# Pairwise bilinear interactions of 40 embedded fields, then a three-layer tower

A Trainium2 kernel in raw Bass, and a series of changes to it. Each change is traced through the code, then its result is given.

The kernel handles 2048 rows in four chunks of 512, with 40 embedding fields packed two to a tile, so a chunk has 20 tiles. The gpsimd queue gathers embedding rows into slots of `rows`. The tensor engine, or a DMA transpose on the sync queue, turns them for `e_t`, and five tiles of the first chunk are instead looked up by one-hot matmuls from tables staged in `z_t`. For each item in `ITEMS` the tensor engine multiplies by weight columns into a seven-bank PSUM ring, and the vector engine multiplies the result by the partner embeddings. The products are summed into `z_ps` by strip matmuls or into `z_b` by the scalar and vector engines, then pass through `z_t` to the tower's layers. Every queue is written out statically, and named semaphores with computed counts order reads, writes and buffer reuse between the queues.

## The inputs

The reference program's inputs, by name, type and shape:

~~~text
dense_ctx: float32 [2048, 16]
ids: int32 [2048, 40]
tbl_0: float32 [125000, 64]
tbl_1: float32 [125000, 64]
tbl_2: float32 [125000, 64]
tbl_3: float32 [1000, 64]
tbl_4: float32 [1000, 64]
tbl_5: float32 [1250, 64]
tbl_6: float32 [1250, 64]
tbl_7: float32 [12500, 64]
tbl_8: float32 [1250, 64]
tbl_9: float32 [12500, 64]
tbl_10: float32 [1250, 64]
tbl_11: float32 [1250, 64]
tbl_12: float32 [1250, 64]
tbl_13: float32 [1250, 64]
tbl_14: float32 [1000, 64]
tbl_15: float32 [1000, 64]
tbl_16: float32 [12500, 64]
tbl_17: float32 [12500, 64]
tbl_18: float32 [12500, 64]
tbl_19: float32 [1000, 64]
tbl_20: float32 [1250, 64]
tbl_21: float32 [1250, 64]
tbl_22: float32 [12500, 64]
tbl_23: float32 [1250, 64]
tbl_24: float32 [1250, 64]
tbl_25: float32 [1000, 64]
tbl_26: float32 [12500, 64]
tbl_27: float32 [1250, 64]
tbl_28: float32 [1250, 64]
tbl_29: float32 [1000, 64]
tbl_30: float32 [1000, 64]
tbl_31: float32 [1000, 64]
tbl_32: float32 [1000, 64]
tbl_33: float32 [1000, 64]
tbl_34: float32 [1250, 64]
tbl_35: float32 [1250, 64]
tbl_36: float32 [1000, 64]
tbl_37: float32 [1000, 64]
tbl_38: float32 [1250, 64]
tbl_39: float32 [1000, 64]
W_top1: float32 [796, 512]
b_top1: float32 [512]
W_top2: float32 [512, 256]
b_top2: float32 [256]
W_top3: float32 [256, 1]
L0_rec_param: float32 [64, 780, 64]
~~~

## The kernel

This version passes the check below.

~~~python
from contextlib import ExitStack
import concourse.bass as bass
from concourse import mybir
F32 = mybir.dt.float32
I32 = mybir.dt.int32
U16 = mybir.dt.uint16
ALU = mybir.AluOpType
ACT = mybir.ActivationFunctionType
AX = mybir.AxisListType
P = 128
E = 64
FIELDS = 40
BATCH = 2048
DENSE = 16
H1, H2 = 512, 256
TILES = FIELDS // 2
NB = 512
CHUNKS = BATCH // NB
BT = NB // P
FIXED = 4
ONE_HOT = (4, 5, 6, 7, 8)
APART = [(m, k) for m in range(FIXED, TILES) for k in range(FIXED, m + m % 2)]
INSIDE = [(m, k) for m in range(FIXED) for k in range(m + m % 2)]
ACROSS = [(m, k) for m in ONE_HOT for k in range(FIXED)]
UNITS = APART + INSIDE + ACROSS
BLOCKS = [(u, jj) for u, (m, k) in enumerate(UNITS) for jj in ((0, 1) if k < m else (0,))]
BLOCKS_OF = [[b for b, (v, _) in enumerate(BLOCKS) if v == u] for u in range(len(UNITS))]
WIDES = [(m, t) for m in range(FIXED, TILES) for t in range(BT)]
NW = BT * (TILES - FIXED)
WIDE_PAIRS = 4 * FIXED
ALL_TILES = CHUNKS * TILES
IDX = FIELDS * BT
PIECE = 6
W_SLOTS = 6
G_SLOTS = 3
PLANE_SLOTS = 2
RING = 7
PROD_SLOTS = 12
WIDE_SLOTS = 4
REDUCE_LAG = 4
COLS = 4
SUMS = 2 * COLS
Z_FIRSTS = [[0, 8, 16, 24, 30, 38]] + [[0, 7, 13, 19, 25, 33]] * (CHUNKS - 1)
ZS = [len(first) - 1 for first in Z_FIRSTS]
PARTS = 2
ZT = 7
Z_SLOTS = ZT + 3
DENSE_TILE = (3, 3, 3, 3)
DENSE_PART = DENSE // COLS
DENSE_AT = [[32 * i + 2 * SUMS // COLS * (first[t + 1] - first[t]) for i in range(COLS)]
            for first, t in zip(Z_FIRSTS, DENSE_TILE)]
SMALL = (3, 4, 14, 15, 19, 25, 29, 30, 31, 32)
OTHERS = [f for f in range(FIELDS) if f not in SMALL]
FIELD_AT = OTHERS[:2 * ONE_HOT[0]] + list(SMALL) + OTHERS[2 * ONE_HOT[0]:]
HOT_P, HOT_J, HOT_SPLIT = 125, 8, 112
HOT_AT = {0: (4, 5), 2: (6,), 10: (7,), 21: (8,)}
FIRST_TILES = [4, 5, 0, 6, 1, 7, 2, 8, 3]
IDX_AFTER = 0
KH1, KH2 = H1 // P, H2 // P
STEPS = KH1 + KH2 + 1
FIRST_TURNED = 9
TURN_AHEAD = 16
TILE_AHEAD = [26, 32, 29, 7, 15, 6, 2, 7, 8, 6, 9, 10, 12, 11, 5, 7, 20, 2, 22, 25]
STEP_AT = [None, [17, 24, 42, 50, 62, 66, 87], [36, 55, 90, 105, 128, 141, 167], [36, 55, 91, 105, 128, 141, 167]]
TURN_LAG = 11
GROUP_LAG = ([7, 2, 8, 6, 7, 3, 5, 7, 5, 7, 4, 4, 4, 4, 5, 5, 9, 5, 5, 5, 6, 6, 5, 7, 6, 6, 6, 7, 8, 8, 7, 7, 7, 7, 7, 8, 6, 7], [7, 6, 5, 3, 7, 5, 5, 8, 7, 6, 6, 6, 4, 4, 4, 6, 6, 5, 4, 6, 6, 7, 8, 8, 7, 6, 6, 5, 5, 3, 3, 3, 7])
BEHIND_LAST = 8
VECTOR_SUMS = [None, [3, 2, 0, 2, 1, 2, 0], [2, 1, 2, 2, 1, 1, 2], [2, 3, 3, 2, 2, 1, 1]]
VECTOR_TOO = [None, [(20, 60, 4)], [], []]
BY_ROW = [0.2, 0.7, 0, 0]
def pair(i, j):
    return i * FIELDS - i * (i + 1) // 2 + j - i - 1
def order(c):
    units = [("unit", u) for u in range(len(UNITS))]
    wides = [("wide", v) for v in range(len(WIDES))]
    items = []
    if c == 0:
        for n in range(len(FIRST_TILES)):
            items += [item for item in units if set(reads(UNITS[item[1]])) <= set(FIRST_TILES[:n + 1]) and item not in items]
        rest = wides[BT * (ONE_HOT[-1] + 1 - FIXED):]
        late = [item for item in units[:len(APART)] if item not in items]
    else:
        rest = wides
        late = units[len(APART):len(APART) + len(INSIDE)] + units[:len(APART)]
    row_first = [sum(UNITS[u][0] < m for _, u in late) for m in range(TILES + 1)]
    at = 0
    for i, (_, v) in enumerate(rest):
        m, t = WIDES[v]
        evenly = (len(late) - BEHIND_LAST) * i / (len(rest) - 1)
        by_row = row_first[m] + (row_first[m + 1] - row_first[m]) * t / BT
        place = max(at, round(BY_ROW[c] * by_row + (1 - BY_ROW[c]) * evenly))
        items += late[at:place] + [("wide", v)]
        at = place
    return items + late[at:]
def reads(unit):
    m, k = unit
    return (m, k) if k < m else (m, m - 1)
ORDERS = [order(c) for c in range(CHUNKS)]
NI = len(ORDERS[0])
ITEMS = [(c, kind, i) for c in range(CHUNKS) for kind, i in ORDERS[c]]
ALL_ITEMS = len(ITEMS)
PLACE = {item: n for n, item in enumerate(ITEMS)}
UNIT_ORDER = [[i for kind, i in ORDERS[c] if kind == "unit"] for c in range(CHUNKS)]
WIDE_ORDER = [[i for kind, i in ORDERS[c] if kind == "wide"] for c in range(CHUNKS)]
U_NUMBER = {own: n for n, own in enumerate((c, u) for c in range(CHUNKS) for u in UNIT_ORDER[c])}
ALL_UNITS = list(U_NUMBER)
W_NUMBER = {own: n for n, own in enumerate((c, v) for c in range(CHUNKS) for v in WIDE_ORDER[c])}
ALL_WIDES = list(W_NUMBER)
BLOCK_ORDER = [[b for u in UNIT_ORDER[c] for b in BLOCKS_OF[u]] for c in range(CHUNKS)]
GROUPS_IN = [first[-1] for first in Z_FIRSTS]
GROUP_FIRSTS = [[min(SUMS * g, len(BLOCK_ORDER[c])) for g in range(GROUPS_IN[c] + 1)] for c in range(CHUNKS)]
ALL_GROUPS = [(c, g) for c in range(CHUNKS) for g in range(GROUPS_IN[c])]
GROUP_NUMBER = {own: n for n, own in enumerate(ALL_GROUPS)}
def row_of(item):
    _, kind, i = item
    return UNITS[i][0] if kind == "unit" else WIDES[i][0]
def part_of(v):
    m = WIDES[v][0]
    return (m - FIXED) * WIDE_PAIRS // P
FIRST_OF = {}
for _n, _item in enumerate(ITEMS):
    FIRST_OF.setdefault((_item[0], row_of(_item)), _n)
def weight_plan():
    columns, place, pieces, at = [], {}, [], {}
    for c in range(CHUNKS):
        first = True
        for kind, i in ORDERS[c]:
            m = row_of((c, kind, i))
            if kind == "wide" and (c, m) in at:
                place[c, kind, i] = at[c, m]
                pieces[at[c, m][0]][2] = PLACE[c, kind, i]
                continue
            size = 1 if kind == "unit" else FIXED
            if first or pieces[-1][1] + size > PIECE:
                if first and c > 2:
                    start = chunk_start
                elif c > 2:
                    start = pieces[-1][0] + pieces[-1][1]
                else:
                    start = len(columns)
                if first and c == 2:
                    chunk_start = start
                pieces.append([start, 0, 0])
                first = False
            piece = pieces[-1]
            place[c, kind, i] = len(pieces) - 1, piece[1]
            if kind == "wide":
                at[c, m] = place[c, kind, i]
            if c < 3:
                columns += [(m, UNITS[i][1])] if kind == "unit" else [(m, k) for k in range(FIXED)]
            piece[1] += size
            piece[2] = max(piece[2], PLACE[c, kind, i])
    return columns, place, pieces
COLUMNS, WEIGHT_PLACE, PIECES = weight_plan()
MLP_BEHIND = 2 * W_SLOTS
IDX_BEHIND = {c: 2 + W_SLOTS + min(WEIGHT_PLACE[c - 1, kind, i][0] for kind, i in ORDERS[c - 1]) for c in range(2, CHUNKS)}
W1_AGAIN = 1 + W_SLOTS + min(p for p, piece in enumerate(PIECES) if piece[2] >= NI + STEP_AT[1][KH1 - 1])
def through(n):
    return 2 * (n + 1)
def z_row(c, i):
    g = i // SUMS
    t = max(t for t in range(ZS[c]) if Z_FIRSTS[c][t] <= g)
    v = i - SUMS * Z_FIRSTS[c][t]
    return t, 32 * (v % COLS) + 2 * (v // COLS)
def pairs_of(b):
    u, jj = BLOCKS[b]
    m, k = UNITS[u]
    if k < m:
        return [(2 * k + f, 2 * m + jj) for f in range(2)]
    return [(2 * m - 2, 2 * m - 1), (2 * m, 2 * m + 1)]
def last_of_group(group):
    c, g = ALL_GROUPS[group]
    return PLACE[c, "unit", BLOCKS[BLOCK_ORDER[c][GROUP_FIRSTS[c][g + 1] - 1]][0]]
def group_at(group):
    c, g = ALL_GROUPS[group]
    return last_of_group(group) + GROUP_LAG[c > 0][g]
def groups_with(number):
    c, u = ALL_UNITS[number]
    return GROUP_NUMBER[c, BLOCK_ORDER[c].index(BLOCKS_OF[u][-1]) // SUMS] + 1
LAST_WIDE = {}
for _c in range(CHUNKS):
    for _v in WIDE_ORDER[_c]:
        LAST_WIDE[_c, part_of(_v)] = _v
ALL_TURNS = list(dict.fromkeys(sorted(LAST_WIDE, key=lambda own: PLACE[own[0], "wide", LAST_WIDE[own]])))
TURN_NUMBER = {own: n for n, own in enumerate(ALL_TURNS)}
def turn_at(turn):
    c, h = ALL_TURNS[turn]
    return PLACE[c, "wide", LAST_WIDE[c, h]] + TURN_LAG
def by_vector_at_step(c, s):
    n = c * NI + STEP_AT[c][s]
    seen = [v for v in WIDE_ORDER[c] if PLACE[c, "wide", v] < n - 1]
    return seen[-VECTOR_SUMS[c][s]:] if VECTOR_SUMS[c][s] else []
BY_VECTOR = {}
for _c in range(1, CHUNKS):
    for _s in range(STEPS):
        BY_VECTOR.update({(_c, _v): _c * NI + STEP_AT[_c][_s] for _v in by_vector_at_step(_c, _s)})
    _late = 0
    for _i, _v in enumerate(WIDE_ORDER[_c]):
        if (_c, _v) not in BY_VECTOR and any(_a <= PLACE[_c, "wide", _v] - _c * NI < _b and _i % _k == 0 for _a, _b, _k in VECTOR_TOO[_c]):
            BY_VECTOR[_c, _v] = PLACE[_c, "wide", _v] + 2
BY_VECTOR = dict(sorted(BY_VECTOR.items(), key=lambda own: (own[1], PLACE[own[0][0], "wide", own[0][1]])))
BY_VECTOR_AT = {}
for _own, _n in BY_VECTOR.items():
    BY_VECTOR_AT.setdefault(_n, []).append(_own)
def fixed_slot(c):
    return c % 2 * FIXED
def slot_of(tile):
    c, m = divmod(tile, TILES)
    if m < FIXED:
        return fixed_slot(c) + m, c // 2 + 1
    n = c * (TILES - FIXED) + m - FIXED - len(ONE_HOT)
    return 2 * FIXED + n % G_SLOTS, n // G_SLOTS + 1
def stationary(item):
    _, kind, i = item
    m = row_of(item)
    if kind == "unit":
        return reads(UNITS[i])
    return (m,)
def tiles_of(item):
    _, kind, i = item
    return stationary(item) if kind == "unit" else [*range(FIXED), WIDES[i][0]]
def last_reader(c, m):
    return max(PLACE[c, kind, i] for kind, i in ORDERS[c] if m in stationary((c, kind, i)))
def by_dma(tile):
    return tile >= FIRST_TURNED
def prep_wanted(tile):
    c, m = divmod(tile, TILES)
    if c > 0:
        first = min(n for n, item in enumerate(ITEMS) if item[0] == c and max(tiles_of(item)) >= m)
        return max(first - TILE_AHEAD[m], last_reader(c - 1, m) + 5)
    first = min(n for n, item in enumerate(ITEMS[:NI]) if m in tiles_of(item))
    return first if not by_dma(tile) else first - 2 - 3 * (m - ONE_HOT[-1]) // 2
PREP_AT = {}
for _tile in reversed(range(ALL_TILES)):
    PREP_AT[_tile] = prep_wanted(_tile)
    if by_dma(_tile) and _tile + 1 < ALL_TILES:
        PREP_AT[_tile] = min(PREP_AT[_tile], PREP_AT[_tile + 1])
def prep_at(tile):
    return PREP_AT[tile]
TILE_ORDER = FIRST_TILES + list(range(len(FIRST_TILES), ALL_TILES))
T_NUMBER = {tile: n for n, tile in enumerate(TILE_ORDER)}
PE_NUMBER = {tile: n for n, tile in enumerate(t for t in TILE_ORDER if not by_dma(t))}
DMA_TILES = [tile for tile in TILE_ORDER if by_dma(tile)]
DMA_NUMBER = {tile: n for n, tile in enumerate(DMA_TILES)}
GATHERED = [tile for tile in range(ALL_TILES) if tile not in ONE_HOT]
TILES_AT = {}
for _t in TILE_ORDER:
    TILES_AT.setdefault(prep_at(_t), []).append(_t)
STEPS_AT = {(_c + 1) * NI + STEP_AT[_c + 1][_s]: (_c, _s) for _c in range(CHUNKS - 1) for _s in range(STEPS)}
TURNS_AT = {turn_at(_i): _i for _i in range(len(ALL_TURNS))}
Z_ORDER = [item for _, item in sorted(
    [(group_at(GROUP_NUMBER[c, Z_FIRSTS[c][t + 1] - 1]) + 0.5, (c, t)) for c in range(CHUNKS) for t in range(ZS[c])]
    + [(turn_at(i) if turn_at(i) < ALL_ITEMS else 2 * ALL_ITEMS + i, (c, ZT - PARTS + h)) for i, (c, h) in enumerate(ALL_TURNS)])]
Z_NUMBER = {item: n for n, item in enumerate(Z_ORDER)}
def z_all(c):
    return max(Z_NUMBER[c, t] for t in range(ZT)) + 1
def bank_plan():
    takers = []
    for n in range(ALL_ITEMS):
        takers += [("tile", t) for t in TILES_AT.get(n, ()) if not by_dma(t)]
        if n in STEPS_AT:
            c, s = STEPS_AT[n]
            takers.append(("step", c * STEPS + s))
        if n in TURNS_AT:
            takers.append(("turn", TURNS_AT[n]))
        takers += [("item", n)] * 2
    takers.append(("step", (CHUNKS - 1) * STEPS))
    takers += [("turn", i) for i in range(len(ALL_TURNS)) if turn_at(i) >= ALL_ITEMS]
    takers += [("step", (CHUNKS - 1) * STEPS + s) for s in range(1, STEPS)]
    banks, before, owner = {}, {}, [None] * RING
    for i, taker in enumerate(takers):
        banks.setdefault(taker, []).append(i % RING)
        before.setdefault(taker, []).append(owner[i % RING])
        owner[i % RING] = taker
    return banks, before
BANKS, BEFORE = bank_plan()
def tile_waits():
    waits, most = {}, 0
    for n, item in enumerate(ITEMS):
        need = max(T_NUMBER[item[0] * TILES + m] for m in tiles_of(item)) + 1
        if need > most:
            waits[n] = most = need
    return waits
TILE_WAITS = tile_waits()
def bilinear_tower(nc, tables, idx, hot_ids, dense_t, weights, w1z, b1c, w2p, b2c, w3c, out):
    with ExitStack() as ctx:
        def sb(name, shape, dt=F32):
            return ctx.enter_context(nc.sbuf_tensor(name, shape, dt))
        def ps(name, shape):
            return ctx.enter_context(nc.psum_tensor(name, shape, F32))
        def sem(name):
            return ctx.enter_context(nc.semaphore(name))
        idx_now = sb("idx_now", [P, 2, IDX], I32)
        rows = sb("rows", [P, 2 * FIXED + G_SLOTS, BT * 2 * E])
        words = sb("words", [P, 2, BT * P], U16)
        planes = sb("planes", [P, PLANE_SLOTS, 2, NB], U16)
        e_t = sb("e_t", [P, TILES, NB])
        w = sb("w", [P, W_SLOTS, PIECE * P])
        prod = sb("prod", [P, PROD_SLOTS, 2, NB])
        wide_prod = sb("wide_prod", [P, WIDE_SLOTS, 2, NB])
        z_b = sb("z_b", [P, PARTS, BT, P])
        z_t = sb("z_t", [P, Z_SLOTS, NB])
        w1 = sb("w1", [P, ZT * H1])
        w2 = sb("w2", [P, KH1, H2])
        w3 = sb("w3", [P, KH2, 32])
        b1 = sb("b1", [P, KH1])
        b2 = sb("b2", [P, KH2])
        h1 = sb("h1", [P, KH1, NB])
        h2 = sb("h2", [P, KH2, NB])
        ident = sb("ident", [P, P])
        strip = sb("strip", [P, 62])
        first_row = sb("first_row", [P, 1], I32)
        first_row_f = sb("first_row_f", [P, 1])
        y = h1[:, 0, 0:P]
        hot_table = [z_t[0:HOT_P, q, :] for q in range(len(SMALL))]
        hot_idx = [(w1[:, NB * q:NB * q + NB] if q < ZT else h1[:, q - ZT, :]).bitcast(I32) for q in range(len(SMALL))]
        hot = [wide_prod[0:HOT_P, q // 2, q % 2, :] for q in range(2 * WIDE_SLOTS)]
        ring = ps("ring", [P, RING, NB])
        z_ps = ps("z_ps", [P, NB])
        consts = sem("consts")
        strip_written = sem("strip_written")
        idx_in = sem("idx_in")
        mlp_in = sem("mlp_in")
        gathered = [sem(f"gathered{i}") for i in range(2 * FIXED + G_SLOTS)]
        gathered_last = [sem(f"gathered_last{i}") for i in range(2 * FIXED + G_SLOTS)]
        w_in = [sem(f"w_in{i}") for i in range(W_SLOTS)]
        dense_in = sem("dense_in")
        hot_in = [sem(f"hot_in{i}") for i in range(len(ONE_HOT))]
        hot_ready = sem("hot_ready")
        hot_used = sem("hot_used")
        rows_known = sem("rows_known")
        transposed = sem("transposed")
        words_turned = sem("words_turned")
        planes_in = [sem(f"planes_in{i}") for i in range(PLANE_SLOTS)]
        e_ready = sem("e_ready")
        t_ready = sem("t_ready")
        t_free = sem("t_free")
        summed = sem("summed")
        reduced_s = sem("reduced_s")
        reduced_v = sem("reduced_v")
        turned = sem("turned")
        z_copied = sem("z_copied")
        step_ps = sem("step_ps")
        step_done = sem("step_done")
        y_out = sem("y_out")
        block = ctx.enter_context(nc.Block())
        def wait_reduced(engine, wides):
            by_vector = sum(own in BY_VECTOR for own in ALL_WIDES[:wides])
            if by_vector:
                engine.wait_ge(reduced_v, by_vector)
            if wides > by_vector:
                engine.wait_ge(reduced_s, wides - by_vector)
        def wait_turned(engine, c, v):
            before = TURN_NUMBER.get((c - 1, part_of(v)))
            if before is not None:
                engine.wait_ge(turned, before + 1)
        def fields(tiles, slots, t):
            if by_dma(tiles[0]):
                return rows[:, slots, :].rearrange("p k (f t e) -> p k f t e", f=2, t=BT)[:, :, :, t, :]
            return rows[:, slots, :].rearrange("p k (t f e) -> p k t f e", f=2, t=BT)[:, :, t, :, :]
        @block.sync
        def _(sp):
            def load(piece):
                slot = piece % W_SLOTS
                start, n, _ = PIECES[piece]
                sp.dma_start(w[:, slot, :n * P], weights[:, start * P:(start + n) * P]).then_inc(w_in[slot], 16)
            def load_w1(layout, t):
                sp.dma_start(w1[:, t * H1:t * H1 + H1],
                             w1z[:, (layout * ZT + t) * H1:(layout * ZT + t + 1) * H1]).then_inc(mlp_in, 16)
            def half_landed(tile):
                slot, use = slot_of(tile)
                sp.wait_ge(gathered[slot], 16 * (BT - 1) * (2 * use - 1))
            def load_idx(c):
                sp.dma_start(idx_now[:, c % 2, :], idx[:, c * IDX:c * IDX + IDX]).then_inc(idx_in, 16)
            def load_tables(i):
                for h in range(2):
                    table = tables[2 * ONE_HOT[i] + h].rearrange("(p j) e -> p (j e)", j=HOT_J)
                    for part in (slice(0, HOT_SPLIT), slice(HOT_SPLIT, HOT_P)):
                        sp.dma_start(z_t[part, 2 * i + h, :], table[part, :]).then_inc(hot_in[i], 16)
            def turn_rows(tile):
                slot, use = slot_of(tile)
                k = DMA_NUMBER[tile]
                plane_slot = k % PLANE_SLOTS
                sp.wait_ge(gathered[slot], use * 2 * (BT - 1) * 16)
                sp.wait_ge(gathered_last[slot], use * 2 * 16)
                if k > 0:
                    sp.wait_ge(planes_in[(k - 1) % PLANE_SLOTS], 4 * 16 * ((k - 1) // PLANE_SLOTS + 1))
                sp.dma_start_transpose(
                    words[:, :, :].rearrange("p f (t b) -> p (f t) b", b=P),
                    rows[:, slot, :].bitcast(U16),
                ).then_inc(words_turned, 16)
                sp.wait_ge(words_turned, 16 * (k + 1))
                if k >= PLANE_SLOTS:
                    sp.wait_ge(e_ready, T_NUMBER[DMA_TILES[k - PLANE_SLOTS]] + 1)
                for f in range(2):
                    for h in range(2):
                        sp.dma_start(planes[E * f:E * f + E, plane_slot, h, :],
                                     words[h::2, f, :]).then_inc(planes_in[plane_slot], 16)
            load_idx(0)
            for i in range(2):
                load_tables(i)
            load(0)
            for i in range(2, len(ONE_HOT)):
                if i == len(ONE_HOT) - 2:
                    sp.wait_ge(gathered[slot_of(0)[0]], 2 * (BT - 1) * 16)
                load_tables(i)
            for piece in range(1, W_SLOTS):
                half_landed(1 + piece // 2)
                load(piece)
            load_idx(1)
            to_turn = list(DMA_TILES)
            for piece in range(W_SLOTS, len(PIECES)):
                while to_turn and prep_at(to_turn[0]) - TURN_AHEAD <= PIECES[piece - W_SLOTS][2]:
                    turn_rows(to_turn.pop(0))
                sp.wait_ge(t_ready, through(PIECES[piece - W_SLOTS][2]))
                load(piece)
                if piece == MLP_BEHIND:
                    for dst, src in ((b1[:, :], b1c), (b2[:, :], b2c), (w3[:, :, :], w3c), (w2[:, :, :], w2p)):
                        sp.dma_start(dst, src).then_inc(mlp_in, 16)
                behind = piece - MLP_BEHIND - 1
                if 0 <= behind < 2 * ZT and behind % 2 == 0:
                    load_w1(0, behind // 2)
                behind = piece - W1_AGAIN
                if 0 <= behind < 2 * ZT and behind % 2 == 0:
                    sp.wait_ge(step_ps, KH1)
                    load_w1(1, behind // 2)
                for c in range(2, CHUNKS):
                    if piece == IDX_BEHIND[c]:
                        sp.wait_ge(words_turned, 16 * (DMA_NUMBER[(c - 1) * TILES - 1] + 1))
                        load_idx(c)
            for tile in to_turn:
                turn_rows(tile)
        @block.gpsimd
        def _(pool):
            nc.gpsimd.memset(ident[:, :], 0.0).then_inc(consts, 1)
            pool.wait_ge(consts, 1)
            nc.gpsimd.affine_select(out=ident[:, :], in_=ident[:, :], compare_op=ALU.not_equal, fill=1.0,
                                    base=0, pattern=[[-1, P]], channel_multiplier=1).then_inc(consts, 1)
            nc.gpsimd.iota(first_row[:, :], [[1, 1]], base=0, channel_multiplier=HOT_J).then_inc(rows_known, 1)
            pool.wait_ge(idx_in, 16)
            for tile in GATHERED:
                c, m = divmod(tile, TILES)
                slot, use = slot_of(tile)
                if c > 0 and m == 0:
                    pool.wait_ge(idx_in, 16 * (c + 1))
                if m < FIXED and use > 1:
                    pool.wait_ge(t_free, through(PLACE[c - 2, "wide", WIDE_ORDER[c - 2][-1]]))
                elif use > 1:
                    last = max(t for t in GATHERED if t < tile and slot_of(t)[0] == slot)
                    if by_dma(last):
                        pool.wait_ge(words_turned, 16 * (DMA_NUMBER[last] + 1))
                    else:
                        pool.wait_ge(transposed, PE_NUMBER[last] + 1)
                for f in range(2):
                    for t in range(BT):
                        col = (m * 2 + f) * BT + t
                        nc.gpsimd.indirect_dma_start(
                            out=fields([tile], slice(slot, slot + 1), t)[:, 0, f, :], out_offset=None, in_=tables[m * 2 + f],
                            in_offset=bass.IndirectOffsetOnAxis(ap=idx_now[:, c % 2, col:col + 1], axis=0),
                        ).then_inc(gathered[slot] if t < BT - 1 else gathered_last[slot], 16)
                    if c > 0 or m > 0 or f > 0:
                        pool.wait_ge(gathered[slot], 16 * (BT - 1) * (f + 1 + 2 * (use - 1)))
        @block.scalar
        def _(act):
            for i in range(len(ONE_HOT)):
                for h in range(2):
                    q = 2 * i + h
                    act.dma_start(hot_idx[q], hot_ids[q:q + 1, :].broadcast_to([P, NB])).then_inc(hot_in[i], 16)
            def prepare(tile):
                c, m = divmod(tile, TILES)
                if by_dma(tile):
                    plane_slot, use = DMA_NUMBER[tile] % PLANE_SLOTS, DMA_NUMBER[tile] // PLANE_SLOTS + 1
                    act.wait_ge(planes_in[plane_slot], 4 * 16 * use)
                else:
                    act.wait_ge(transposed, PE_NUMBER[tile] + 1)
                if c > 0:
                    act.wait_ge(t_free, through(last_reader(c - 1, m)))
                if by_dma(tile):
                    nc.scalar.activation(e_t[:, m, :].bitcast(U16).rearrange("p (b h) -> p b h", h=2),
                                         planes[:, plane_slot, :, :].rearrange("p h b -> p b h"),
                                         ACT.Copy).then_inc(e_ready, 1)
                else:
                    nc.scalar.activation(e_t[:, m, :], ring[:, BANKS["tile", tile][0], :], ACT.Copy).then_inc(e_ready, 1)
            def z_slot(c, t):
                number = Z_NUMBER[c, t]
                if number >= Z_SLOTS:
                    act.wait_ge(step_ps, Z_ORDER[number - Z_SLOTS][0] * STEPS + KH1)
                return number % Z_SLOTS
            def copy_z(c, t):
                slot = z_slot(c, t)
                act.wait_ge(summed, GROUP_NUMBER[c, Z_FIRSTS[c][t + 1] - 1] + 1)
                nc.scalar.activation(z_t[:, slot, :], z_ps[:, :], ACT.Copy).then_inc(z_copied, 1)
                if t == DENSE_TILE[c]:
                    act.wait_ge(z_copied, Z_NUMBER[c, t] + 1)
                    for part, row in enumerate(DENSE_AT[c]):
                        act.dma_start(z_t[row:row + DENSE_PART, slot, :],
                                      dense_t[DENSE_PART * part:DENSE_PART * part + DENSE_PART,
                                              c * NB:c * NB + NB]).then_inc(dense_in, 16)
            def copy_part(turn):
                c, h = ALL_TURNS[turn]
                slot = z_slot(c, ZT - PARTS + h)
                act.wait_ge(turned, turn + 1)
                nc.scalar.activation(z_t[:, slot, :], ring[:, BANKS["turn", turn][0], :],
                                     ACT.Copy).then_inc(z_copied, 1)
            def reduce(c, v):
                m, t = WIDES[v]
                slot = W_NUMBER[c, v] % WIDE_SLOTS
                wait_turned(act, c, v)
                act.wait_ge(t_free, through(PLACE[c, "wide", v]))
                h, first = divmod((m - FIXED) * WIDE_PAIRS, P)
                for jj in range(2):
                    for i in range(2 * FIXED):
                        products = wide_prod[:, slot, jj, E * i:E * i + E]
                        col = first + 2 * FIXED * jj + i
                        last = nc.scalar.activation(products, products, ACT.Copy, accum_out=z_b[:, h, t, col:col + 1])
                last.then_inc(reduced_s, 1)
            def finish_step(c, s):
                src = ring[:, BANKS["step", c * STEPS + s][0], :]
                act.wait_ge(step_ps, c * STEPS + s + 1)
                if s < KH1:
                    if s == 0 and c > 0:
                        act.wait_ge(y_out, 16 * BT * c)
                    nc.scalar.activation(h1[:, s, :], src, ACT.Relu, bias=b1[:, s:s + 1]).then_inc(step_done, 1)
                elif s < KH1 + KH2:
                    h = s - KH1
                    nc.scalar.activation(h2[:, h, :], src, ACT.Relu, bias=b2[:, h:h + 1]).then_inc(step_done, 1)
                else:
                    nc.scalar.activation(y, src[:, 0:P], ACT.Copy).then_inc(step_done, 1)
                    act.wait_ge(step_done, (c + 1) * STEPS)
                    for r in range(BT):
                        act.dma_start(out[:, c * NB + P * r:c * NB + P * r + P], y[32 * r:32 * r + 1, :]).then_inc(y_out, 16)
            for n in range(ALL_ITEMS + max(GROUP_LAG[1]) + 1):
                for tile in TILES_AT.get(n, ()):
                    prepare(tile)
                if n == NI:
                    act.wait_ge(mlp_in, (4 + ZT) * 16)
                if n in STEPS_AT:
                    finish_step(*STEPS_AT[n])
                if n in TURNS_AT and n < ALL_ITEMS:
                    copy_part(TURNS_AT[n])
                for c, t in Z_ORDER:
                    if t < ZS[c] and group_at(GROUP_NUMBER[c, Z_FIRSTS[c][t + 1] - 1]) == n:
                        copy_z(c, t)
                done = n - REDUCE_LAG
                if 0 <= done < ALL_ITEMS and ITEMS[done][1] == "wide":
                    c, _, v = ITEMS[done]
                    if (c, v) not in BY_VECTOR:
                        reduce(c, v)
            for turn in range(len(ALL_TURNS)):
                if turn_at(turn) >= ALL_ITEMS:
                    copy_part(turn)
            c = CHUNKS - 1
            for s in range(STEPS):
                finish_step(c, s)
            act.wait_ge(y_out, 16 * BT * CHUNKS)
        @block.vector
        def _(dve):
            nc.vector.memset(strip[:, :], 0.0).then_inc(strip_written, 1)
            dve.wait_ge(strip_written, 1)
            nc.vector.memset(strip[0:E, 30:31], 1.0).then_inc(strip_written, 1)
            nc.vector.memset(strip[E:P, 31:32], 1.0).then_inc(strip_written, 1)
            nc.vector.memset(z_b[:, 0, :, 0:WIDE_PAIRS * (FIRST_TURNED - FIXED)], 0.0).then_inc(strip_written, 1)
            def unit(n, c, u):
                m, k = UNITS[u]
                number = U_NUMBER[c, u]
                if number >= PROD_SLOTS:
                    dve.wait_ge(summed, groups_with(number - PROD_SLOTS))
                dst, banks = prod[:, number % PROD_SLOTS, :, :], BANKS["item", n]
                for j, bank in enumerate(banks):
                    dve.wait_ge(t_ready, 2 * n + j + 1)
                    if k == m:
                        half = slice(E * j, E * j + E)
                        nc.vector.tensor_tensor(dst[half, 0, :], ring[half, bank, :], e_t[half, m - 1 + j, :],
                                                ALU.mult).then_inc(t_free, 1)
                    else:
                        nc.vector.tensor_tensor(dst[:, j, :], ring[:, bank, :], e_t[:, k, :],
                                                ALU.mult).then_inc(t_free, 1)
            def wide(n, c, v):
                m, t = WIDES[v]
                number = W_NUMBER[c, v]
                if number >= WIDE_SLOTS:
                    wait_reduced(dve, number - WIDE_SLOTS + 1)
                dst = wide_prod[:, number % WIDE_SLOTS, :, :].rearrange("p j (k f e) -> p j k f e", k=FIXED, f=2)
                src = ring[:, :, :].rearrange("p b (k f e) -> p b k f e", k=FIXED, f=2)
                fixed = [c * TILES + k for k in range(FIXED)]
                for j, bank in enumerate(BANKS["item", n]):
                    dve.wait_ge(t_ready, 2 * n + j + 1)
                    nc.vector.tensor_tensor(dst[:, j, :, :, :], src[:, bank, :, :, :],
                                            fields(fixed, slice(fixed_slot(c), fixed_slot(c) + FIXED), t),
                                            ALU.mult).then_inc(t_free, 1)
            def reduce(c, v):
                m, t = WIDES[v]
                h, first = divmod((m - FIXED) * WIDE_PAIRS, P)
                wait_turned(dve, c, v)
                dve.wait_ge(t_free, through(PLACE[c, "wide", v]))
                nc.vector.tensor_reduce(z_b[:, h, t, first:first + WIDE_PAIRS],
                                        wide_prod[:, W_NUMBER[c, v] % WIDE_SLOTS, :, :].rearrange(
                                            "p j (i f) -> p (j i) f", f=E), AX.X, ALU.add).then_inc(reduced_v, 1)
            def one_hot(tile):
                i = ONE_HOT.index(tile)
                dve.wait_ge(hot_in[i], 6 * 16)
                for j in range(HOT_J):
                    for h in range(2):
                        number = (i * HOT_J + j) * 2 + h
                        if number >= len(hot):
                            before = number - len(hot)
                            if before % (2 * HOT_J) == 2 * HOT_J - 1:
                                dve.wait_ge(transposed, PE_NUMBER[ONE_HOT[before // (2 * HOT_J)]] + 1)
                            else:
                                dve.wait_ge(hot_used, before + 1 - before // (2 * HOT_J))
                        nc.vector.tensor_scalar(hot[number % len(hot)], hot_idx[2 * i + h][0:HOT_P, :], first_row_f[0:HOT_P, :],
                                                float(j), ALU.subtract, ALU.is_equal).then_inc(hot_ready, 1)
            dve.wait_ge(rows_known, 1)
            nc.vector.tensor_copy(first_row_f[:, :], first_row[:, :]).then_inc(rows_known, 1)
            dve.wait_ge(rows_known, 2)
            for n, (c, kind, i) in enumerate(ITEMS):
                for tile in HOT_AT.get(n, ()):
                    one_hot(tile)
                for own in BY_VECTOR_AT.get(n, ()):
                    reduce(*own)
                if kind == "unit":
                    unit(n, c, i)
                else:
                    wide(n, c, i)
        @block.tensor
        def _(pe):
            pe.wait_ge(consts, 2)
            pe.wait_ge(strip_written, 4)
            def take_bank(taker, i=0):
                before, bank = BEFORE[taker][i], BANKS[taker][i]
                if before is not None:
                    kind, n = before
                    if kind == "turn":
                        pe.wait_ge(z_copied, Z_NUMBER[ALL_TURNS[n][0], ZT - PARTS + ALL_TURNS[n][1]] + 1)
                    elif kind == "item":
                        pe.wait_ge(t_free, 2 * n + BANKS[before].index(bank) + 1)
                    else:
                        pe.wait_ge(*{"tile": (e_ready, T_NUMBER.get(n, 0) + 1), "step": (step_done, n + 1)}[kind])
                return ring[:, bank, :]
            def look_up_tile(tile):
                i = ONE_HOT.index(tile)
                dst = take_bank(("tile", tile))
                pe.wait_ge(hot_in[i], 6 * 16)
                for j in range(HOT_J):
                    for h in range(2):
                        number = (i * HOT_J + j) * 2 + h
                        pe.wait_ge(hot_ready, number + 1)
                        last = nc.tensor.matmul(dst[E * h:E * h + E, :], hot_table[2 * i + h][:, E * j:E * j + E],
                                                hot[number % len(hot)], start=j == 0, stop=j == HOT_J - 1)
                        if (j, h) != (HOT_J - 1, 1):
                            last.then_inc(hot_used, 1)
                last.then_inc(transposed, 1)
            def transpose_tile(tile):
                slot, use = slot_of(tile)
                pe.wait_ge(gathered[slot], use * 2 * (BT - 1) * 16)
                pe.wait_ge(gathered_last[slot], use * 2 * 16)
                dst = take_bank(("tile", tile))
                for t in range(BT):
                    last = nc.tensor.transpose(dst[:, P * t:P * t + P], rows[:, slot, 2 * E * t:2 * E * t + 2 * E], ident[:, :])
                last.then_inc(transposed, 1)
            def turn_part(turn):
                c, h = ALL_TURNS[turn]
                wait_reduced(pe, W_NUMBER[c, LAST_WIDE[c, h]] + 1)
                dst = take_bank(("turn", turn))
                for t in range(BT):
                    last = nc.tensor.transpose(dst[:, P * t:P * t + P], z_b[:, h, t, :], ident[:, :])
                last.then_inc(turned, 1)
            def bilinear(n, c, kind, i):
                m = row_of((c, kind, i))
                if n in TILE_WAITS:
                    pe.wait_ge(e_ready, TILE_WAITS[n])
                piece, o = WEIGHT_PLACE[c, kind, i]
                slot = piece % W_SLOTS
                if o == 0:
                    pe.wait_ge(w_in[slot], 16 * (piece // W_SLOTS + 1))
                diagonal = kind == "unit" and UNITS[i][1] == m
                for b, jj in enumerate((1, 0) if diagonal else (0, 1)):
                    field = slice(E * jj, E * jj + E)
                    dst = take_bank(("item", n), b)
                    if kind == "unit":
                        nc.tensor.matmul(dst, w[field, slot, P * o:P * o + P],
                                         e_t[field, m - 1 if diagonal and b == 0 else m, :],
                                         start=True, stop=True).then_inc(t_ready, 1)
                    else:
                        t = WIDES[i][1]
                        nc.tensor.matmul(dst, e_t[field, m, P * t:P * t + P],
                                         w[field, slot, P * o:P * o + FIXED * P],
                                         start=True, stop=True).then_inc(t_ready, 1)
            def sum_group(group):
                c, g = ALL_GROUPS[group]
                t = max(t for t in range(ZS[c]) if Z_FIRSTS[c][t] <= g)
                if g == Z_FIRSTS[c][t] and group > 0:
                    before = (c, t - 1) if t > 0 else (c - 1, ZS[c - 1] - 1)
                    pe.wait_ge(z_copied, Z_NUMBER[before] + 1)
                pe.wait_ge(t_free, through(last_of_group(group)))
                first, end = GROUP_FIRSTS[c][Z_FIRSTS[c][t]], GROUP_FIRSTS[c][Z_FIRSTS[c][t + 1]]
                for i in range(GROUP_FIRSTS[c][g], GROUP_FIRSTS[c][g + 1]):
                    u, jj = BLOCKS[BLOCK_ORDER[c][i]]
                    col, r = (i - first) % COLS, (i - first) // COLS
                    last = nc.tensor.matmul(z_ps[32 * col:32 * col + 32, :], strip[:, 30 - 2 * r:62 - 2 * r],
                                            prod[:, U_NUMBER[c, u] % PROD_SLOTS, jj, :],
                                            start=i < first + COLS, stop=i + COLS >= end)
                last.then_inc(summed, 1)
            def layer1(c, h, t, dst, start, stop):
                return nc.tensor.matmul(dst, w1[:, t * H1 + P * h:t * H1 + P * h + P],
                                        z_t[:, Z_NUMBER[c, t] % Z_SLOTS, :], start=start, stop=stop)
            def layer2(h, k, dst):
                return nc.tensor.matmul(dst, w2[:, k, P * h:P * h + P], h1[:, k, :], start=k == 0, stop=k == KH1 - 1)
            def layer3(k, dst):
                for r in range(BT):
                    last = nc.tensor.matmul(dst[32 * r:32 * r + 32, 0:P], w3[:, k, :], h2[:, k, P * r:P * r + P],
                                            start=k == 0, stop=k == KH2 - 1)
                return last
            def tower_step(c, s):
                dst = take_bank(("step", c * STEPS + s))
                if s < KH1:
                    if s == 0:
                        pe.wait_ge(mlp_in, (4 + (ZT if c == 0 else 2 * ZT)) * 16)
                        pe.wait_ge(z_copied, z_all(c))
                        pe.wait_ge(dense_in, (c + 1) * 16 * COLS)
                    for t in range(ZT):
                        last = layer1(c, s, t, dst, t == 0, t == ZT - 1)
                elif s < KH1 + KH2:
                    pe.wait_ge(step_done, c * STEPS + KH1)
                    for k in range(KH1):
                        last = layer2(s - KH1, k, dst)
                else:
                    pe.wait_ge(step_done, c * STEPS + KH1 + KH2)
                    for k in range(KH2):
                        last = layer3(k, dst)
                last.then_inc(step_ps, 1)
            group = 0
            for n, (c, kind, i) in enumerate(ITEMS):
                for tile in TILES_AT.get(n, ()):
                    if tile in ONE_HOT:
                        look_up_tile(tile)
                    elif not by_dma(tile):
                        transpose_tile(tile)
                if n in STEPS_AT:
                    tower_step(*STEPS_AT[n])
                if n in TURNS_AT:
                    turn_part(TURNS_AT[n])
                bilinear(n, c, kind, i)
                while group < len(ALL_GROUPS) and group_at(group) <= n:
                    sum_group(group)
                    group += 1
            c = CHUNKS - 1
            early = sorted(range(ZT), key=lambda t: Z_NUMBER[c, t])
            late = [t for t in early if t == ZS[c] - 1
                    or t >= ZS[c] and turn_at(TURN_NUMBER[c, t - ZT + PARTS]) >= ALL_ITEMS]
            early = [t for t in early if t not in late]
            first = take_bank(("step", c * STEPS))
            pe.wait_ge(z_copied, max(Z_NUMBER[c, t] for t in early) + 1)
            pe.wait_ge(dense_in, (c + 1) * 16 * COLS)
            for t in early:
                layer1(c, 0, t, first, t == early[0], False)
            while group < len(ALL_GROUPS):
                sum_group(group)
                group += 1
            for turn in range(len(ALL_TURNS)):
                if turn_at(turn) >= ALL_ITEMS:
                    turn_part(turn)
            banks = [first] + [take_bank(("step", c * STEPS + s)) for s in range(1, KH1)]
            for s in range(1, KH1):
                for t in early:
                    layer1(c, s, t, banks[s], t == early[0], False)
            pe.wait_ge(z_copied, z_all(c))
            for s in range(KH1):
                for t in late:
                    last = layer1(c, s, t, banks[s], False, t == late[-1])
                last.then_inc(step_ps, 1)
            banks = [take_bank(("step", c * STEPS + s)) for s in range(KH1, STEPS)]
            for k in range(KH1):
                pe.wait_ge(step_done, c * STEPS + k + 1)
                for h in range(KH2):
                    last = layer2(h, k, banks[h])
                    if k == KH1 - 1:
                        last.then_inc(step_ps, 1)
            for k in range(KH2):
                pe.wait_ge(step_done, c * STEPS + KH1 + k + 1)
                last = layer3(k, banks[KH2])
            last.then_inc(step_ps, 1)
def kernel(**inputs):
    import numpy as np
    import concourse.bacc as bacc
    from concourse.bass_utils import run_bass_kernel_spmd
    tables = [np.ascontiguousarray(inputs[f"tbl_{f}"]) for f in FIELD_AT]
    ids = np.asarray(inputs["ids"])[:, FIELD_AT]
    hot_ids = np.ascontiguousarray(ids[:NB, 2 * ONE_HOT[0]:2 * ONE_HOT[-1] + 2].T)
    ids = ids.reshape(CHUNKS, BT, P, FIELDS)
    idx = np.ascontiguousarray(ids.transpose(2, 0, 3, 1).reshape(P, CHUNKS * IDX))
    param = np.asarray(inputs["L0_rec_param"])
    def matrix(p, q):
        p, q = FIELD_AT[p], FIELD_AT[q]
        return param[:, pair(q, p)] if q < p else param[:, pair(p, q)].T
    def pair_at(p, q):
        return pair(*sorted((FIELD_AT[p], FIELD_AT[q])))
    weights = np.zeros((P, len(COLUMNS), 2, E), param.dtype)
    for n, (m, k) in enumerate(COLUMNS):
        if k < m:
            for jj in range(2):
                for f in range(2):
                    weights[E * jj:E * jj + E, n, f] = matrix(2 * m + jj, 2 * k + f)
        else:
            weights[E:P, n, 0] = matrix(2 * m - 1, 2 * m - 2)
            weights[:E, n, 1] = matrix(2 * m, 2 * m + 1)
    weights = weights.reshape(P, len(COLUMNS) * P)
    w_top1 = np.asarray(inputs["W_top1"])
    w1z = np.zeros((2, ZT, P, H1), w_top1.dtype)
    w_dense = w_top1[FIELDS * (FIELDS - 1) // 2:]
    for c in range(2):
        for i, b in enumerate(BLOCK_ORDER[c]):
            t, r = z_row(c, i)
            for f, (p, q) in enumerate(pairs_of(b)):
                w1z[c, t, r + f] = w_top1[pair_at(p, q)]
        for v in WIDE_ORDER[c]:
            m, _ = WIDES[v]
            for jj in range(2):
                for i in range(2 * FIXED):
                    h, r = divmod((m - FIXED) * WIDE_PAIRS + 2 * FIXED * jj + i, P)
                    w1z[c, ZT - PARTS + h, r] = w_top1[pair_at(i, 2 * m + jj)]
        for part, row in enumerate(DENSE_AT[c]):
            w1z[c, DENSE_TILE[c], row:row + DENSE_PART] = w_dense[DENSE_PART * part:DENSE_PART * part + DENSE_PART]
    w3c = np.zeros((P, H2 // P, 32), w_top1.dtype)
    w3c[:, :, 0] = np.asarray(inputs["W_top3"]).reshape(H2 // P, P).T
    arrays = {
        "idx": idx,
        "hot_ids": hot_ids,
        "dense_t": np.ascontiguousarray(np.asarray(inputs["dense_ctx"]).T),
        "weights": weights,
        "w1z": np.ascontiguousarray(w1z.transpose(2, 0, 1, 3).reshape(P, 2 * ZT * H1)),
        "b1c": np.ascontiguousarray(np.asarray(inputs["b_top1"]).reshape(H1 // P, P).T),
        "w2p": np.ascontiguousarray(np.asarray(inputs["W_top2"]).reshape(H1 // P, P, H2).transpose(1, 0, 2)),
        "b2c": np.ascontiguousarray(np.asarray(inputs["b_top2"]).reshape(H2 // P, P).T),
        "w3c": w3c,
    }
    nc = bacc.Bacc("TRN2", target_bir_lowering=False, num_devices=1)
    def dram(name, a):
        return nc.dram_tensor(name, a.shape, mybir.dt.from_np(a.dtype), kind="ExternalInput").ap()
    table_aps = [dram(f"tbl_{f}", a) for f, a in enumerate(tables)]
    aps = {name: dram(name, a) for name, a in arrays.items()}
    out = nc.dram_tensor("y_out_dram", (1, BATCH), F32, kind="ExternalOutput").ap()
    bilinear_tower(nc, table_aps, aps["idx"], aps["hot_ids"], aps["dense_t"], aps["weights"], aps["w1z"], aps["b1c"],
                   aps["w2p"], aps["b2c"], aps["w3c"], out)
    arrays.update({f"tbl_{f}": a for f, a in enumerate(tables)})
    r = run_bass_kernel_spmd(nc, [arrays], core_ids=[0])
    return r.results[0]["y_out_dram"].reshape(BATCH, 1)
~~~

## The check

Each version is built for the chip and then run in the instruction-level simulator with its race detector on. The run must end, and the outputs must be finite and agree with the reference within bounds. A version can fail by a data race (a PSUM bank conflict among them), a semaphore race, a deadlock, NaN or inf, wrong values, a read of memory that it has not written, or a refusal by the build. The simulator fills memory that was never written with NaN and refuses most reads of bytes that still belong to an earlier tile.

## Change 1, to the kernel above

~~~diff
--- before.py
+++ after.py
@@ -369,7 +369,7 @@
                              w1z[:, (layout * ZT + t) * H1:(layout * ZT + t + 1) * H1]).then_inc(mlp_in, 16)
             def half_landed(tile):
                 slot, use = slot_of(tile)
-                sp.wait_ge(gathered[slot], 16 * (BT - 1) * (2 * use - 1))
+                sp.wait_ge(gathered[slot], 16 * BT * (2 * use - 1))
             def load_idx(c):
                 sp.dma_start(idx_now[:, c % 2, :], idx[:, c * IDX:c * IDX + IDX]).then_inc(idx_in, 16)
             def load_tables(i):
@@ -381,8 +381,7 @@
                 slot, use = slot_of(tile)
                 k = DMA_NUMBER[tile]
                 plane_slot = k % PLANE_SLOTS
-                sp.wait_ge(gathered[slot], use * 2 * (BT - 1) * 16)
-                sp.wait_ge(gathered_last[slot], use * 2 * 16)
+                sp.wait_ge(gathered[slot], use * 2 * BT * 16)
                 if k > 0:
                     sp.wait_ge(planes_in[(k - 1) % PLANE_SLOTS], 4 * 16 * ((k - 1) // PLANE_SLOTS + 1))
                 sp.dma_start_transpose(
@@ -402,7 +401,7 @@
             load(0)
             for i in range(2, len(ONE_HOT)):
                 if i == len(ONE_HOT) - 2:
-                    sp.wait_ge(gathered[slot_of(0)[0]], 2 * (BT - 1) * 16)
+                    sp.wait_ge(gathered[slot_of(0)[0]], 2 * BT * 16)
                 load_tables(i)
             for piece in range(1, W_SLOTS):
                 half_landed(1 + piece // 2)
@@ -457,9 +456,9 @@
                         nc.gpsimd.indirect_dma_start(
                             out=fields([tile], slice(slot, slot + 1), t)[:, 0, f, :], out_offset=None, in_=tables[m * 2 + f],
                             in_offset=bass.IndirectOffsetOnAxis(ap=idx_now[:, c % 2, col:col + 1], axis=0),
-                        ).then_inc(gathered[slot] if t < BT - 1 else gathered_last[slot], 16)
+                        ).then_inc(gathered[slot], 16)
                     if c > 0 or m > 0 or f > 0:
-                        pool.wait_ge(gathered[slot], 16 * (BT - 1) * (f + 1 + 2 * (use - 1)))
+                        pool.wait_ge(gathered[slot], 16 * BT * (f + 1 + 2 * (use - 1)))
         @block.scalar
         def _(act):
             for i in range(len(ONE_HOT)):
@@ -652,8 +651,7 @@
                 last.then_inc(transposed, 1)
             def transpose_tile(tile):
                 slot, use = slot_of(tile)
-                pe.wait_ge(gathered[slot], use * 2 * (BT - 1) * 16)
-                pe.wait_ge(gathered_last[slot], use * 2 * 16)
+                pe.wait_ge(gathered[slot], use * 2 * BT * 16)
                 dst = take_bank(("tile", tile))
                 for t in range(BT):
                     last = nc.tensor.transpose(dst[:, P * t:P * t + P], rows[:, slot, 2 * E * t:2 * E * t + 2 * E], ident[:, :])
~~~

The `gathered_last` increments are folded into `gathered`, so all `BT` gathers of a half count on one semaphore per slot, and the waits are rescaled to `BT`. Two things are to be checked: whether every wait on `gathered` names a count reached only when a definite set of gathers has landed, and whether no engine still waits on or increments `gathered_last`.

In the gpsimd loop each gather now adds 16 to `gathered[slot]`, so a half adds 4 × 16 = 64 and a tile 128. The wait `16 * BT * (f + 1 + 2 * (use - 1))` equals everything issued on that slot so far; only tile 0 skips it after its first half. `half_landed` runs for tiles 1, 2 and 3 and asks for 64. Their second halves are issued behind the pool's own wait for 64, so only the first four gathers can make that count. The sync queue's wait on tile 0's slot asks for 2 * 4 * 16 = 128, all eight gathers. `turn_rows` and `transpose_tile` ask for `use * 2 * BT * 16`, the whole total through that use. Each count stands for one set.

`gathered_last` was incremented in the gpsimd loop and waited on in `turn_rows` and `transpose_tile`. The diff removes all three uses together and leaves only the allocation, so no wait is left without increments and no increment without its wait.

Verdict: it passes the check.

Result: the version passed the check.

## Change 2, on top of change 1

This one passes the check and is taken as given; a later change starts from it.

~~~diff
--- before.py
+++ after.py
@@ -322,7 +322,6 @@
         idx_in = sem("idx_in")
         mlp_in = sem("mlp_in")
         gathered = [sem(f"gathered{i}") for i in range(2 * FIXED + G_SLOTS)]
-        gathered_last = [sem(f"gathered_last{i}") for i in range(2 * FIXED + G_SLOTS)]
         w_in = [sem(f"w_in{i}") for i in range(W_SLOTS)]
         dense_in = sem("dense_in")
         hot_in = [sem(f"hot_in{i}") for i in range(len(ONE_HOT))]
~~~

## Change 3, to the kernel above

~~~diff
--- before.py
+++ after.py
@@ -369,7 +369,7 @@
                              w1z[:, (layout * ZT + t) * H1:(layout * ZT + t + 1) * H1]).then_inc(mlp_in, 16)
             def half_landed(tile):
                 slot, use = slot_of(tile)
-                sp.wait_ge(gathered[slot], 16 * (BT - 1) * (2 * use - 1))
+                sp.wait_ge(gathered[slot], 16 * BT * (2 * use - 1))
             def load_idx(c):
                 sp.dma_start(idx_now[:, c % 2, :], idx[:, c * IDX:c * IDX + IDX]).then_inc(idx_in, 16)
             def load_tables(i):
~~~

The wait in `half_landed` is raised from `BT - 1` to `BT` gathers per half, with the `gathered` and `gathered_last` increments left as they were. Two things are to be checked: whether the new count on `gathered[slot]` is reached by a definite set of gathers, and whether the sync queue's later `load(piece)` calls still find every wait satisfiable.

In the gpsimd loop `gathered[slot]` is incremented only for `t < BT - 1`, three gathers per half; the fourth counts on `gathered_last[slot]`. The first call, `half_landed(1)` for piece 1, now asks for 16 * 4 * 1 = 64 on `gathered[1]`. Tile 1's first half raises that semaphore to 48. The pool waits for exactly 16 * (BT - 1) = 48 and then issues the second half, with three more gathers on the same semaphore. One of these must supply the step to 64, and no line orders the three among themselves, so any of them can. The count names no definite set, and the wait is a semaphore race. Tiles 2 and 3 have the same arithmetic.

The two halves of a tile raise `gathered[slot]` to 96, above 64, so each wait is satisfiable and `load(piece)` for pieces 1 to 5 is reached without a deadlock. Those loads copy `weights` into unused slots of `w` and read no rows. A chip would not be harmed; what breaks is the rule that one set of increments must meet a wait.

Verdict: it fails with a semaphore race.

Result: the version failed with a semaphore race.

~~~text
SemaphoreRace: SP (I-76) waits for semaphore $105 gathered1 >= 64, which can be met by Pool (I-1130) (incremented it to 16), Pool (I-1133) (incremented it to 32), Pool (I-1136) (incremented it to 48), Pool (I-1143) (incremented it to 64) and also by Pool (I-1130) (incremented it to 16), Pool (I-1133) (incremented it to 32), Pool (I-1136) (incremented it to 48), Pool (I-1149) (incremented it to 96): on hardware the wait may pass after either.
~~~

## Change 4, on top of change 2

~~~diff
--- before.py
+++ after.py
@@ -400,7 +400,7 @@
             load(0)
             for i in range(2, len(ONE_HOT)):
                 if i == len(ONE_HOT) - 2:
-                    sp.wait_ge(gathered[slot_of(0)[0]], 2 * BT * 16)
+                    sp.wait_ge(gathered[slot_of(0)[0]], 2 * (BT - 1) * 16)
                 load_tables(i)
             for piece in range(1, W_SLOTS):
                 half_landed(1 + piece // 2)
~~~

The sync queue's wait on tile 0's slot, before it loads the later one-hot tables, is lowered from eight gathers' worth to six. Two things are to be checked: whether the `load_tables` calls behind the wait need no data from tile 0's rows, and whether the lowered count on `gathered` stands for a definite set of tile 0's gathers.

`load_tables` copies `tables[2 * ONE_HOT[i] + h]` from DRAM into `z_t` and counts on `hot_in[i]`. Neither side of the copy is `rows`, and the readers of those tables wait on `hot_in[i]`. The wait in front of i = 3 therefore only paces the sync queue, and the copies behind it need nothing from tile 0.

In the version it starts from, all eight gathers of tile 0 add 16 to `gathered[0]`, t = BT - 1 of each half included, for a total of 128. The pool's condition `if c > 0 or m > 0 or f > 0` skips the wait after tile 0's first half, so all eight can be in flight together. The lowered wait is 2 * (4 - 1) * 16 = 96, six gathers' worth. The Trainium skill's page "DMA: Bandwidth & Descriptors" gives no order among DMAs across the 16 engines, so any six of the eight can make 96, from either half. The count stands for no definite set: a semaphore race. A chip would lose no data here, since `transpose_tile` still waits for the full 128 before it reads the rows.

Verdict: it fails with a semaphore race.

Result: the version failed with a semaphore race.

~~~text
SemaphoreRace: SP (I-67) waits for semaphore $104 gathered0 >= 96, which can be met by Pool (I-1034) (incremented it to 16), Pool (I-1037) (incremented it to 32), Pool (I-1040) (incremented it to 48), Pool (I-1043) (incremented it to 64), Pool (I-1046) (incremented it to 80), Pool (I-1049) (incremented it to 96) and also by Pool (I-1040) (incremented it to 48), Pool (I-1043) (incremented it to 64), Pool (I-1046) (incremented it to 80), Pool (I-1049) (incremented it to 96), Pool (I-1052) (incremented it to 112), Pool (I-1055) (incremented it to 128): on hardware the wait may pass after either.
~~~
